# Decoder layer with self-attention, cross-attention and top-2 expert feed-forward

A Trainium2 kernel in raw Bass, and a series of changes to it. Each change is traced through the code, then its result is given.

The kernel walks 64 steps, 32 self-attention and 32 cross-attention, with cross attention six slots behind, and then runs the routed experts in a loop over token tiles. Each engine has its own program in a block: the Tensor engine makes scores, sums and projections, the Scalar engine exponentials and evacuations, the Vector engine maxima, residuals and routing, Pool normalisation and scatters, and SP the loads and layout copies. Group-wide work (projections, transposes, gate logits, positions) is cut into items placed by `FIRST_ITEMS`, `PERIOD`, `LAST` and `TAIL_ITEMS`, which pass through the two PSUM banks `W` under `s_w` and `s_wf`. Normalised tokens with their gate weights go into `pay`, which has two halves by group parity, and Pool scatters them to `routed` by the indices in `dest`. All order between engines comes from counted semaphores.

## The inputs

The reference program's inputs, by name, type and shape:

~~~text
x: float32 [32, 128, 128]
ctx_1024: float32 [32, 77, 128]
L0_attn_Wq: float32 [128, 128]
L0_attn_bq: float32 [128]
L0_attn_Wk: float32 [128, 128]
L0_attn_bk: float32 [128]
L0_attn_Wv: float32 [128, 128]
L0_attn_bv: float32 [128]
L0_attn_Wp: float32 [128, 128]
L0_attn_bp: float32 [128]
L0_xattn_Wq: float32 [128, 128]
L0_xattn_bq: float32 [128]
L0_xattn_Wk: float32 [128, 128]
L0_xattn_bk: float32 [128]
L0_xattn_Wv: float32 [128, 128]
L0_xattn_bv: float32 [128]
L0_xattn_Wo: float32 [128, 128]
L0_xattn_bo: float32 [128]
L0_ffn_Wg: float32 [128, 8]
L0_ffn_bg: float32 [8]
L0_ffn_W1: float32 [8, 128, 512]
L0_ffn_b1: float32 [8, 512]
L0_ffn_W2: float32 [8, 512, 128]
L0_ffn_b2: float32 [8, 128]
L0_ffn_gamma: float32 [128]
L0_ffn_beta: float32 [128]
~~~

## The kernel

This version passes the check below. Parts that the changes do not touch are left out, as marked.

~~~python
import concourse.bass as bass
from concourse import mybir
from contextlib import ExitStack
F32 = mybir.dt.float32
F16 = mybir.dt.float16
BF16 = mybir.dt.bfloat16
I32 = mybir.dt.int32
U32 = mybir.dt.uint32
ALU = mybir.AluOpType
ACT = mybir.ActivationFunctionType
AX = mybir.AxisListType
P = 128
SEQS, L, D, LC = 32, 128, 128, 77
H, HD = 16, 8
GS = 4
NG = SEQS // GS
TOK = GS * L
CTOK = GS * LC
NJ, NB = 4, 4
VW = 32
VG = 16
SCALE = 1.0 / 8.0 ** 0.5
EPS = 1e-5
E, HID = 8, 512
NTOK = SEQS * L
TOPK = 2
HC = HID // P
REGION = NTOK + P
ROUND = 8
NT = -(-((NTOK * TOPK) // P + E - 1) // ROUND) * ROUND
PAYW = D + 2
SPARE = E * REGION
YROWS = TOPK * NTOK
LAG = 6
CTXS = 2
PERIOD = {
    (0, 0): [(1, "k2", -1)],
    (0, 1): [(1, "v2", -1), (3, "x2t", -1)],
    (1, 0): [(0, "q2", -1), (2, "xnt", 1)],
    (1, 1): [(0, "q", 1), (2, "rq", 1)],
    (2, 0): [(0, "k", 1), (2, "rk", 1)],
    (2, 1): [(1, "v", 1), (3, "x3t", -2)],
    (3, 0): [(2, "log", -2)],
    (3, 1): [(1, "pos", -2)],
}
SLOTS = SEQS + LAG
LAST = {SEQS: [(0, "x2t"), (1, "k2"), (2, "q2"), (3, "v2")], SEQS + 1: []}
FIRST_ITEMS = [(name, 0) for name in ("xnt", "q", "rq", "k", "rk", "v")]
class Step:
    def __init__(self, at, slot, cross):
        self.at, self.slot, self.cross = at, slot, cross
        self.seq = slot - LAG if cross else slot
        self.group, self.i = self.seq // GS, self.seq % GS
        self.keys = LC if cross else L
def steps_of():
    out = []
    for slot in range(SLOTS):
        if slot < SEQS:
            out.append(Step(len(out), slot, False))
        if slot >= LAG:
            out.append(Step(len(out), slot, True))
    return out
STEPS = steps_of()
NS = len(STEPS)
SELF_STEP = {st.seq: st.at for st in STEPS if not st.cross}
CROSS_STEP = {st.seq: st.at for st in STEPS if st.cross}
def parts_of(st):
    if not st.cross and st.slot < LAG:
        return (0, 1)
    if st.cross and st.slot >= SEQS:
        return (0, 1)
    return (1,) if st.cross else (0,)
def items_at(st, j):
    out = []
    if st.slot in LAST:
        return [(name, NG - 1) for at, name in LAST[st.slot] if at == j]
    for part in parts_of(st):
        for at, name, ahead in PERIOD[(st.slot % GS, part)]:
            g = st.slot // GS + ahead
            if part == 1 and not st.cross:
                at = NJ - 1
            if part == 0 and st.cross:
                at = 0
            if at == j and 0 <= g < NG:
                out.append((name, g))
    return out
def places(st, slot, part):
    return st.slot // GS if st.slot % GS == slot and part in parts_of(st) else None
ALL_ITEMS = FIRST_ITEMS + [it for st in STEPS for j in range(NJ) for it in items_at(st, j)]
TAIL_ITEMS = [(name, g) for g in range(NG) for name in ("x3t", "log", "pos") if (name, g) not in ALL_ITEMS]
ITEM_NO = {it: n for n, it in enumerate(ALL_ITEMS + TAIL_ITEMS)}
# ... lines 92 to 94 left out
def decoder_layer(nc, x, ctx_t, w_self, b_self, bp, w_cross, b_cross, bo, wg, bg, w1, b1, w2, b2,
# ... lines 96 to 98 left out
    with stack:
        def sb(name, shape, dt=F32):
            return stack.enter_context(nc.sbuf_tensor(name, shape, dt))
        def pb(name, shape, dt=F32):
            return stack.enter_context(nc.psum_tensor(name, shape, dt))
        def sem(name):
            return stack.enter_context(nc.semaphore(name))
        x_rows = x.rearrange("(g i) l d -> l g i d", i=GS)
        out_rows = out.rearrange("s l d -> l s d")
        routed = nc.dram_tensor("routed", (SPARE + P, PAYW), F32, kind="Internal").ap()
        expert_out = nc.dram_tensor("expert_out", (YROWS + P, D), F32, kind="Internal").ap()
        def parts_in_dram(name, width):
            return nc.dram_tensor(name, (2, P, width), F16, kind="Internal").ap()
# ... lines 112 to 140 left out
        RING = 2 * GS
# ... lines 142 to 225 left out
        FC = 4
        CHUNKS = SEQS // FC
# ... lines 228 to 232 left out
        S = [pb(f"S{i}", [P, 512]) for i in range(2)]
        ST = [pb(f"ST{i}", [P, 512]) for i in range(2)]
        AV = pb("AV", [P, 512])
        SM = pb("SM", [P, 512])
        W = [pb(f"W{i}", [P, 512]) for i in range(2)]
        SUM = (S[0], S[1], ST[0], ST[1])
# ... lines 239 to 270 left out
        s_q2hi = sem("s_q2hi")
        s_k2lo = sem("s_k2lo")
        s_q2lo = sem("s_q2lo")
        s_xn1 = sem("s_xn1")
        s_parts = sem("s_parts")
        s_x1 = sem("s_x1")
        s_xn2 = sem("s_xn2")
        s_gap = sem("s_gap")
        s_gexp = sem("s_gexp")
        s_keep = [sem(f"s_keep{i}") for i in range(2)]
        s_edges = sem("s_edges")
        s_pay = sem("s_pay")
        s_rowid = sem("s_rowid")
        s_place = sem("s_place")
        s_last = sem("s_last")
        s_seen = sem("s_seen")
        s_copy = sem("s_copy")
        s_x1c = sem("s_x1c")
        s_none = sem("s_none")
        s_hot = sem("s_hot")
        s_scat = sem("s_scat")
        s_out = sem("s_out")
        s_park = {name: sem(f"s_park_{name}") for name in ("q", "k", "q2", "k2")}
        s_rep = {name: sem(f"s_rep_{name}") for name in ("q", "k", "q2", "k2")}
        def row_tile(p):
            return (p + 1) % NJ
        def sm_count(what, s):
            if what == "maxima":
                return 1 if s == 0 else 4 * s - 2
            c = {"sums": 3, "normed": 4, "projected": 5}[what] + 4 * s
            return c - 1 if s == NS - 1 else c
        def scat_count(g):
            return 16 * (GS * TOPK * (g + 1) + 1)
        def wait_alone(eng, s, value):
            eng.compute_val(value)
            eng.wait_ge(s_ready, 1)
            eng.wait_ge(s, value)
        def expert_turns(eng, turn):
            for i in range(-2, ROUND + 1):
                turn(0, i, lambda k, i=i: i + k >= 0)
            with eng.Fori(1, NT // ROUND - 1) as m:
                for c in range(1, ROUND + 1):
                    turn(m, c, lambda k: True)
            for c in range(1, ROUND + 1):
                turn(NT // ROUND - 1, c, lambda k, c=c: NT - ROUND + c + k < NT)
        def times_gamma(eng, n):
            r3 = xn3all[:, n * FC * D:(n + 1) * FC * D].rearrange("p (s d) -> p s d", d=D)
            eng.tensor_tensor(r3, r3, gammar[:, :].unsqueeze(1).to_broadcast([P, FC, D]), ALU.mult).then_inc(s_gam[n % 2], 1)
        s_wts = sem("s_wts")
        s_cnt = sem("s_cnt")
# ... lines 321 to 346 left out
        FIRST = (
# ... lines 348 to 350 left out
        CONSTS = (
# ... lines 352 to 358 left out
        ) + tuple((bqk2[32 * b:32 * b + 32, :], by_row(b_cross, 3, b)) for b in range(NB)) + tuple(
            (onesr[32 * j:32 * j + 32, :, :], ones_rows[32 * j:32 * j + 32, j, :, :]) for j in range(NJ))
        SET_STEPS = 7
        block = stack.enter_context(nc.Block())
        @block.sync
        def _(sp):
            sp.dma_start(xin[:, :, :], x_rows[:, 0, :, :]).then_inc(s_x, 16)
            for dst, src in FIRST:
                sp.dma_start(dst, src).then_inc(s_first, 16)
            for dst, src in CONSTS:
                sp.dma_start(dst, src).then_inc(s_const, 16)
            sp.dma_start(ctxb[:, :], ctx_t[:, 0:CTOK]).then_inc(s_ctx, 16)
            sp.dma_start(edges[:, :], tile_edge).then_inc(s_edges, 16)
            def weights(e):
                at = slice(e * HID, (e + 1) * HID)
                sp.dma_start(w1s[:, at], w1[e, :, :]).then_inc(s_wts, 16)
                sp.dma_start(w2s[:, at].rearrange("p (c d) -> p c d", d=D),
                             w2[e, :, :].rearrange("(c p) d -> p c d", p=P)).then_inc(s_wts, 16)
            def load_x(g):
                sp.wait_ge(s_xfree, g)
                sp.dma_start(xin[:, :, :], x_rows[:, g, :, :]).then_inc(s_x, 16)
            def load_ctx(g):
                bank, c = item("v2", g - 1)
                sp.wait_ge(s_w[bank], c)
                sp.dma_start(ctxb[:, :], ctx_t[:, g * CTOK:(g + 1) * CTOK]).then_inc(s_ctx, 16)
# ... lines 384 to 391 left out
            def rows_q(g):
                sp.wait_ge(s_parts, 2 * g + 1)
                park("q", q_parts, rpart[:, 0, :, :], g)
                spread("q", q_parts, qs[:, g % 2, :, :], g, True)
            def rows_k(g):
                sp.wait_ge(s_parts, 2 * g + 2)
                park("k", k_parts, rpart[:, 1, :, :], g)
                spread("k", k_parts, ks[:, g % 2, :, :], g, False)
            def rows_q2(g):
                sp.wait_ge(s_q2lo, g + 1)
                park("q2", q2_parts, q2part[:, :, :], g)
                spread("q2", q2_parts, q2s[:, g % 2, :, :], g, True)
            def rows_k2(g):
                sp.wait_ge(s_k2lo, g + 1)
                park("k2", k2_parts, k2part[:, :, :], g)
                spread("k2", k2_parts, k2s[:, g % 2, :, :], g, False)
            def keep(g):
                sp.wait_ge(s_xn2, CROSS_STEP[g * GS + GS - 1] + 1)
                at = slice(g * GS * D, (g + 1) * GS * D)
                sp.dma_start(xn3all[:, at].rearrange("p (i d) -> p i d", d=D), pay[:, g % 2, :, 0, 0:D]).then_inc(s_keep[g % 2], 16)
            rows_q(0)
            load_x(1)
            rows_k(0)
            for e in range(E):
                weights(e)
            for p in range(SLOTS // GS + 1):
                if 0 <= p - 1 < NG:
                    rows_k2(p - 1)
                    if p < NG:
# ... lines 421 to 427 left out
                if 0 <= p - 2 < NG:
                    keep(p - 2)
            sp.wait_ge(s_scat, 16)
            sp.dma_start(routed[SPARE:SPARE + P, :], filler[:, :]).then_inc(s_fill, 16)
            sp.wait_ge(s_cnti, 1)
# ... lines 433 to 435 left out
            sp.wait_ge(s_fill, 16 * (E + 1))
            sp.wait_ge(s_scat, scat_count(NG - 1))
            sp.wait_ge(s_tab, 1)
            def load(m, c):
# ... lines 440 to 462 left out
        def _(pe):
            mm = nc.tensor.matmul
            tr = nc.tensor.transpose
            pe.wait_ge(s_ready, 1)
            pe.wait_ge(s_first, 16 * len(FIRST))
            def heads_of(st, j, b):
                rows = slice(32 * j, 32 * j + 32)
# ... lines 470 to 505 left out
            def values(st, m):
                if m == 0 and st.at:
                    pe.wait_ge(s_ot, st.at)
                pe.wait_ge(s_exp, NJ * st.at + 2 * m + 2)
                v = va2 if st.cross else va
                for second in range(2):
                    for pair in range(2):
                        for j in (2 * m, 2 * m + 1):
                            b, c = 2 * pair + second, 2 * (j % 2) + pair
                            at = VW * (st.i * H + NB * j + b) + VG * (1 - second)
                            last = mm(AV[32 * c:32 * c + 32, m * L:(m + 1) * L], v[0:st.keys, st.group % 2, at:at + VW],
                                      prob[0:st.keys, j, b * L:(b + 1) * L], start=(second == 0), stop=(second == 1))
                last.then_inc(s_av, 1)
            def small(what, st):
                c = sm_count(what, st.at)
                if c > 1:
                    pe.wait_ge(s_smf, c - 1)
                if what == "maxima":
                    pe.wait_ge(s_max, NJ * st.at + NJ)
                    tr(SMb, nmp[:, :, :].rearrange("p j c -> p (j c)"), idb[:, :]).then_inc(s_sm, 1)
                elif what == "sums":
                    pe.wait_ge(s_ot, st.at + 1)
                    for m in range(2):
                        last = tr(SM[:, m * L:(m + 1) * L], ots[:, m * L:(m + 1) * L], idf[:, :])
                    last.then_inc(s_sm, 1)
                elif what == "normed":
                    tr(SM[:, 0:L], onorm[:, :, :].rearrange("p h c -> p (h c)"), idf[:, :]).then_inc(s_sm, 1)
                else:
                    w = wcross[:, 3, :] if st.cross else wself[:, 5, :]
                    mm(SM[:, 0:D], onormt[:, :], w, start=True, stop=True).then_inc(s_sm, 1)
            def work(name, g):
                bank, c = item(name, g)
                w = W[bank]
                if c > 1:
                    pe.wait_ge(s_wf[bank], c - 1)
                if name == "xnt":
                    pe.wait_ge(s_xn1, g * GS + GS)
                    for i in range(GS):
                        last = tr(w[:, i * L:(i + 1) * L], xn1[:, i, :], idf[:, :])
                elif name in ("q", "rq", "k", "rk"):
                    fb, fc = item("xnt", g)
                    pe.wait_ge(s_wf[fb], fc)
                    if g == 0:
                        pe.wait_ge(s_perm, 4)
                    last = mm(w[:, :], wqk[:, ("q", "rq", "k", "rk").index(name), :], xnt[:, :], start=True, stop=True)
                elif name == "v":
                    for i in range(GS):
                        last = mm(w[:, i * D:(i + 1) * D], xnt[:, i * L:(i + 1) * L], wself[:, 4, :], start=True, stop=True)
                elif name == "k2":
                    pe.wait_ge(s_ctx, g * 16 + 16)
                    if g == 0:
                        pe.wait_ge(s_perm, 6)
                    last = mm(w[:, 0:CTOK], wqk2[:, 1, :], ctxb[:, :], start=True, stop=True)
                elif name == "v2":
                    for i in range(GS):
                        last = mm(w[0:LC, i * D:(i + 1) * D], ctxb[:, i * LC:(i + 1) * LC], wcross[:, 2, :],
                                  start=True, stop=True)
                elif name == "x2t":
                    pe.wait_ge(s_xn2, SELF_STEP[g * GS + GS - 1] + 1)
                    for i in range(GS):
                        last = tr(w[:, i * L:(i + 1) * L], xn2[:, (g * GS + i) % RING, :], idf[:, :])
                elif name == "q2":
                    fb, fc = item("x2t", g)
                    pe.wait_ge(s_wf[fb], fc)
                    last = mm(w[:, :], wqk2[:, 0, :], x2t[:, :], start=True, stop=True)
                elif name == "x3t":
                    pe.wait_ge(s_xn2, CROSS_STEP[g * GS + GS - 1] + 1)
                    for i in range(GS):
                        last = tr(w[:, i * L:(i + 1) * L], pay[:, g % 2, i, 0, 0:D], idf[:, :])
                elif name == "log":
                    fb, fc = item("x3t", g)
                    pe.wait_ge(s_wf[fb], fc)
                    for i in range(GS):
                        last = mm(w[:, i * E:(i + 1) * E], xn3t[:, i * L:(i + 1) * L], wgs[:, :], start=True, stop=True)
                else:
                    pe.wait_ge(s_hot, g + 1)
                    pe.wait_ge(s_seen, g + 1)
                    hb = hotb[:, :, :]
                    mm(w[:, 0:GS * E], upperb[:, :], hb.rearrange("p i e -> p (i e)"), start=True, stop=False)
                    for i in range(1, GS):
                        mm(w[:, i * E:GS * E], onesb[:, :], hb[:, 0:GS - i, :].rearrange("p i e -> p (i e)"),
                           start=False, stop=False)
                    for i in range(GS):
                        last = mm(w[:, i * E:(i + 1) * E], onesb[:, :], seenb[:, :], start=False, stop=(i == GS - 1))
                last.then_inc(s_w[bank], 1)
            def step(st, before, after):
                for j in range(NJ):
                    shifted(st, j, beside=after if j < NJ - 1 else None)
                    if before and j < 3:
                        small(("sums", "normed", "projected")[j], before)
                    if j == 2:
                        if after:
                            scores(after, 3)
                        values(st, 0)
                    for name, g in items_at(st, j):
                        work(name, g)
                if after:
                    small("maxima", after)
                values(st, 1)
            for name, g in FIRST_ITEMS:
                work(name, g)
            pe.wait_ge(s_const, 16 * len(CONSTS))
            pe.wait_ge(s_bvb, 2)
            mm(S[0][:, 0:D], bvb[:, 0, :], wself[:, 5, :], start=True, stop=True).then_inc(s_cbp, 1)
            mm(S[1][:, 0:D], bvb[:, 1, :], wcross[:, 3, :], start=True, stop=True).then_inc(s_cbp, 1)
            pe.wait_ge(s_set, SET_STEPS)
            pe.wait_ge(s_cb, 2)
# ... lines 613 to 615 left out
            for st in STEPS:
                step(st, STEPS[st.at - 1] if st.at else None, STEPS[st.at + 1] if st.at + 1 < NS else None)
            for what in ("sums", "normed", "projected"):
                small(what, STEPS[-1])
# ... lines 620 to 633 left out
            def turn(m, c, has):
# ... lines 635 to 637 left out
                if has(2):
                    n, k, r = m * ROUND + c + 2, (c + 2) % 2, (c + 2) % ROUND
                    pe.wait_ge(s_xr[r], (m + (c + 2) // ROUND) * 16 + 16)
                    tr(W[k][:, 0:P], xr[:, r, 0:D], idf[:, :]).then_inc(s_xp, 1)
                if has(1):
# ... lines 643 to 674 left out
        def _(act):
            act.wait_ge(s_ready, 1)
            act.activation(gexp[:, :], half[:, :], ACT.Copy)
            def move(dst, src, s, **kw):
                act.activation(dst, src, ACT.Copy).then_inc(s, 1)
# ... lines 680 to 684 left out
            def small(what, st):
                act.wait_ge(s_sm, sm_count(what, st.at))
                if what == "maxima":
                    move(nmt[:, :], SMb, s_smf)
                else:
                    move(onormt[:, :], SM[:, 0:L], s_smf)
# ... lines 691 to 693 left out
            def high_part(g, k):
                act.wait_ge(s_sum, 2 * g + k + 1)
                if g:
                    act.wait_ge(s_park["q" if k == 0 else "k"], 16 * g)
                act.activation(rpart[:, k, 0, :], ra[:, k, :], ACT.Copy).then_inc(s_rhi, 1)
            def work(name, g):
                bank, c = item(name, g)
                w = W[bank]
                if name in ("q", "rq", "k", "rk", "log", "pos"):
                    return
                act.wait_ge(s_w[bank], c)
                if name == "xnt":
                    move(xnt[:, :], w[:, :], s_wf[bank])
                elif name == "v":
                    move(va[:, g % 2, VG:].rearrange("p (n c) -> p n c", c=VW)[:, :, 0:HD],
                         w[:, :].rearrange("p (n c) -> p n c", c=HD), s_wf[bank])
                elif name == "k2":
                    if g:
                        act.wait_ge(s_park["k2"], 16 * g)
                    act.activation(k2part[:, 0, :], w[:, 0:CTOK], ACT.Identity, bias=bqk2[:, 1:2]).then_inc(s_k2hi, 1)
                elif name == "v2":
                    move(va2[0:LC, g % 2, VG:].rearrange("p (n c) -> p n c", c=VW)[:, :, 0:HD],
                         w[0:LC, :].rearrange("p (n c) -> p n c", c=HD), s_wf[bank])
                elif name == "x2t":
                    move(x2t[:, :], w[:, :], s_wf[bank])
                elif name == "q2":
                    if g:
                        act.wait_ge(s_park["q2"], 16 * g)
                    act.activation(q2part[:, 0, :], w[:, :], ACT.Identity, bias=bqk2[:, 0:1]).then_inc(s_q2hi, 1)
                elif name == "x3t":
                    move(xn3t[:, :], w[:, :], s_wf[bank])
                    act.activation(pay[:, g % 2, :, 1, 0:D], pay[:, g % 2, :, 0, 0:D], ACT.Copy).then_inc(s_copy, 1)
            def gate(g):
                act.wait_ge(s_gap, g + 1)
                act.activation(gexp[:, :], gap[:, :], ACT.Exp).then_inc(s_gexp, 1)
            def step(st, before, after):
                if before:
                    sums_out(before)
                for j in range(NJ):
                    exps(st, j)
                    if j == 1 and before:
                        small("normed", before)
                    for name, g in items_at(st, j):
                        work(name, g)
                    if j == 1 and (p := places(st, 2, 0)) is not None and p + 1 < NG:
                        high_part(p + 1, 0)
                    if j == 2 and (p := places(st, 2, 1)) is not None and p + 1 < NG:
                        high_part(p + 1, 1)
                    if j == 1 and (p := places(st, 3, 1)) is not None and 0 <= p - 2 < NG:
                        gate(p - 2)
                if after:
                    small("maxima", after)
            act.wait_ge(s_first, 16 * len(FIRST))
            for k in range(4):
                act.activation(wqk[:, k, :].rearrange("p (b j d) -> p b j d", b=NB, j=NJ),
                               wself[:, k, :].rearrange("p (j b d) -> p b j d", j=NJ, b=NB), ACT.Copy).then_inc(s_perm, 1)
            for name, g in FIRST_ITEMS:
# ... lines 751 to 753 left out
                if name in ("rq", "rk"):
                    high_part(0, ("rq", "rk").index(name))
            act.wait_ge(s_const, 16 * len(CONSTS))
            for k in range(2):
                act.activation(wqk2[:, k, :].rearrange("p (b j d) -> p b j d", b=NB, j=NJ),
# ... lines 759 to 789 left out
        def _(dve):
            V = nc.vector
            dve.wait_ge(s_ready, 1)
            def bias_rows():
                dve.wait_ge(s_const, 16 * len(CONSTS))
                V.tensor_scalar(bvb[:, 0, :], idf[:, :], 0.0, bself[:, 4:5], ALU.mult, ALU.add).then_inc(s_bvb, 1)
                V.tensor_scalar(bvb[:, 1, :], idf[:, :], 0.0, bcross[:, 2:3], ALU.mult, ALU.add).then_inc(s_bvb, 1)
# ... lines 797 to 799 left out
            def statistics(g):
                dve.wait_ge(s_x, g * 16 + 16)
                for i in range(GS):
                    V.bn_stats(st1[:, i, :], xin[:, i, :]).then_inc(s_raw1, 1)
                dve.wait_ge(s_raw1, g * GS + GS)
                for i in range(GS):
                    V.bn_aggr(mv1[:, i, :], st1[:, i, :]).then_inc(s_st1, 1)
            def normed_group(g):
                dve.wait_ge(s_nrm1, g * 2 + 2)
                for i in range(GS):
                    V.tensor_scalar(xn1[:, i, :], xin[:, i, :], mv1[:, i, 0:1], rs1[:, i:i + 1],
                                    ALU.subtract, ALU.mult).then_inc(s_xn1, 1)
            def maxima(st, p):
                dve.wait_ge(s_S, NJ * st.at + p + 1)
                V.tensor_reduce(nmp[:, row_tile(p), 0:NB], S[p % 2][:, 0:NB * st.keys].rearrange("p (b k) -> p b k", b=NB),
                                AX.X, ALU.max, negate=True).then_inc(s_max, 1)
            def norm_rows(st):
                dve.wait_ge(s_sm, sm_count("sums", st.at))
# ... lines 818 to 843 left out
            def work(name, g):
                bank, c = item(name, g)
                w = W[bank]
                w3 = w[:, :].rearrange("p (i l) -> p i l", i=GS)
                if name in ("q", "rq", "k", "rk"):
                    n = ("q", "rq", "k", "rk").index(name)
                    table, to = (sinb, rb) if n % 2 else (cosb, ra)
                    dve.wait_ge(s_w[bank], c)
                    if n % 2 == 0 and g:
                        dve.wait_ge(s_parts, 2 * (g - 1) + n // 2 + 1)
                    V.scalar_tensor_tensor(
                        to[:, n // 2, :].rearrange("p (i l) -> p i l", i=GS), w3, bqk[:, n:n + 1],
                        table[:, :].unsqueeze(1).to_broadcast([P, GS, L]), ALU.add, ALU.mult).then_inc(s_wf[bank], 1)
                elif name == "k2":
                    dve.wait_ge(s_k2hi, g + 1)
                    V.scalar_tensor_tensor(k2part[:, 1, :], w[:, 0:CTOK], bqk2[:, 1:2], k2part[:, 0, :],
                                           ALU.add, ALU.subtract).then_inc(s_k2lo, 1)
                    dve.wait_ge(s_k2lo, g + 1)
                    V.tensor_copy(free_mark[:, :], half[:, 0:1]).then_inc(s_wf[bank], 1)
                elif name == "q2":
                    dve.wait_ge(s_q2hi, g + 1)
                    V.scalar_tensor_tensor(q2part[:, 1, :], w[:, :], bqk2[:, 0:1], q2part[:, 0, :],
                                           ALU.add, ALU.subtract).then_inc(s_q2lo, 1)
                    dve.wait_ge(s_q2lo, g + 1)
                    V.tensor_copy(free_mark[:, :], half[:, 0:1]).then_inc(s_wf[bank], 1)
                elif name == "log":
                    choose(g, w, bank, c)
                elif name == "pos":
                    place(g, w, bank, c)
            CHOOSE = 2 * GS + 2
            def routed_step(g, n, ins, alone=False, wait=True):
                ins.then_inc(s_route, 1)
                if wait and alone:
# ... lines 877 to 879 left out
            def choose(g, w, bank, c):
# ... lines 881 to 884 left out
                for i in range(GS):
                    routed_step(g, i + 1, V.max(top[:, i, :], lg[:, i, :]), alone=True, wait=(i == GS - 1))
                for i in range(GS):
                    routed_step(g, GS + i + 1, V.max_index(topi[:, i, :], top[:, i, :], lg[:, i, :]), wait=False)
            def mark(g):
                n = 2 * GS
                dve.wait_ge(s_route, g * CHOOSE + n)
                routed_step(g, n + 1, V.tensor_copy(topf[:, :, :], topi[:, :, 0:TOPK]))
                routed_step(g, n + 2, V.tensor_tensor(
                    hot[:, :, :, :], iota8.unsqueeze(1).unsqueeze(1).to_broadcast([P, GS, TOPK, E]),
                    topf[:, :, :].unsqueeze(3).to_broadcast([P, GS, TOPK, E]), ALU.is_equal))
                V.tensor_tensor(hotb[:, :, :], hot[:, :, 0, :], hot[:, :, 1, :], ALU.add).then_inc(s_hot, 1)
                V.tensor_tensor(gap[:, :], top[:, :, 1], top[:, :, 0], ALU.subtract).then_inc(s_gap, 1)
            def place(g, w, bank, c):
                dve.wait_ge(s_w[bank], c)
                V.tensor_tensor(slot[:, :, :], w[:, 0:GS * E].rearrange("p (i e) -> p i e", e=E),
                                ebaser.unsqueeze(1).to_broadcast([P, GS, E]), ALU.add).then_inc(s_wf[bank], 1)
                V.tensor_copy(pay[:, g % 2, :, :, D + 1].bitcast(I32), rowid[:, g * GS:(g + 1) * GS, :]).then_inc(s_rowid, 1)
            def place_last():
                n = 0
                def did(ins):
                    nonlocal n
                    n += 1
                    ins.then_inc(s_last, 1)
                    dve.wait_ge(s_last, n)
                bank, c = item("pos", NG - 1)
                dve.wait_ge(s_wf[bank], c)
                did(V.tensor_tensor(picked[:, :, :, :], hot[:, :, :, :],
                                    slot[:, :, :].unsqueeze(2).to_broadcast([P, GS, TOPK, E]), ALU.mult))
                did(V.tensor_reduce(destf[:, :, :], picked[:, :, :, :], AX.X, ALU.add))
                dve.wait_ge(s_scat, scat_count(NG - 2))
                V.tensor_copy(dest[:, :, :], destf[:, :, :])
                dve.wait_ge(s_gexp, NG)
                did(V.tensor_scalar(gden[:, :], gexp[:, :], 1.0, None, ALU.add))
                did(V.reciprocal(pay[:, (NG - 1) % 2, :, 0, D], gden[:, :]))
                V.tensor_tensor(pay[:, (NG - 1) % 2, :, 1, D], gexp[:, :], pay[:, (NG - 1) % 2, :, 0, D], ALU.mult).then_inc(s_pay, 1)
            def step(st, before, after):
                for j in range(NJ):
                    if after:
                        maxima(after, j)
                    if before and j == 0:
                        norm_rows(before)
                    if before and j == 2:
                        residual(before)
                    if before and j == 3:
                        residual_statistics(before)
                    if j == 1 and (p := places(st, 0, 0)) is not None and p + 1 < NG:
                        statistics(p + 1)
                    if j == 2 and (p := places(st, 0, 1)) is not None and p + 1 < NG:
                        normed_group(p + 1)
                    if j == len(parts_of(st)) - 1 and (p := places(st, 3, 1)) is not None and 0 <= p - 2 < NG:
                        mark(p - 2)
                    for name, g in items_at(st, j):
                        work(name, g)
            statistics(0)
            normed_group(0)
            dve.wait_ge(s_first, 16 * len(FIRST))
            for name, g in FIRST_ITEMS:
                work(name, g)
            bias_rows()
# ... lines 945 to 947 left out
            for st in STEPS:
                step(st, STEPS[st.at - 1] if st.at else None, STEPS[st.at + 1] if st.at + 1 < NS else None)
            norm_rows(STEPS[-1])
            residual(STEPS[-1])
# ... lines 952 to 954 left out
                    mark(g)
                work(name, g)
            place_last()
            nt = 0
            def did(ins):
                nonlocal nt
                ins.then_inc(s_tabs, 1)
                nt += 1
                dve.wait_ge(s_tabs, nt)
            dve.wait_ge(s_edges, 16)
            dve.wait_ge(s_cnt, 1)
            did(V.tensor_copy(counts[:, :], S[0][0:1, 0:E]))
            V.tensor_copy(countsi[:, :], counts[:, :]).then_inc(s_cnti, 1)
            did(V.memset(ones8[:, :], 1.0))
            did(V.tensor_tensor(over[:, :, :], counts[:, :].unsqueeze(2).to_broadcast([1, E, SEQS]),
                                edges[:, 0:SEQS].unsqueeze(1).to_broadcast([1, E, SEQS]), ALU.is_gt))
            did(V.tensor_reduce(tiles[:, 0, :], over[:, :, :], AX.X, ALU.add))
            did(V.tensor_tensor_scan(tiles[:, 1, :], ones8[:, :], tiles[:, 0, :], 0.0, ALU.mult, ALU.add))
            did(V.tensor_scalar(tiles[:, 2, :], tiles[:, 0, :], -float(P), float(REGION), ALU.mult, ALU.add))
            number = edges[:, SEQS:SEQS + NT]
            did(V.tensor_tensor(isof[:, 0, :, :], number.unsqueeze(2).to_broadcast([1, NT, E]),
                                tiles[:, 1, :].unsqueeze(1).to_broadcast([1, NT, E]), ALU.is_ge))
# ... lines 977 to 996 left out
            def turn(m, c, has):
# ... lines 998 to 1009 left out
                if has(0):
                    n, k, r = m * ROUND + c, c % 2, c % ROUND
                    e = expert_of(m, c)
                    dve.wait_ge(s_y, n + 1)
                    V.tensor_tensor(ys[:, k, :], (AV, SM)[k][:, 0:D], b2row[:, bass.ds(e, D)], ALU.add).then_inc(s_ys, 1)
                    dve.wait_ge(s_ys, n + 1)
                    if has(-4):
                        dve.wait_ge(s_sc[c % 4], (m * 2 + c // 4) * 16)
                    V.tensor_scalar(yw[:, c % 4, :], ys[:, k, :], xr[:, r, D:D + 1], None, ALU.mult).then_inc(s_yw, 1)
            expert_turns(dve, turn)
            def chunk_statistics(n):
# ... lines 1021 to 1028 left out
            def chunk_out(n):
# ... lines 1030 to 1036 left out
                dve.wait_ge(s_xb, n + 1)
                V.tensor_tensor(x2all[:, at], xn3all[:, at], x2all[:, at], ALU.add).then_inc(s_fin, 1)
            for n in range(CHUNKS + 2):
                if n < CHUNKS:
# ... lines 1041 to 1044 left out
        def _(pool):
            G = nc.gpsimd
            G.memset(half[:, :], -0.5).then_inc(s_ready, 1)
            pool.wait_ge(s_ready, 1)
            def set_up():
                G.memset(minus1[:, :], -1.0).then_inc(s_set, 1)
# ... lines 1051 to 1057 left out
            def set_up_later():
                pool.dma_start(filler[:, :], fill).then_inc(s_scat, 16)
                G.memset(onesb[:, :], 1.0).then_inc(s_none, 1)
                G.memset(seenb[:, :], 0.0).then_inc(s_none, 1)
                G.memset(seen[:, :], 0.0).then_inc(s_none, 1)
                G.memset(pay[:, :, :, :, :], 0.0).then_inc(s_none, 1)
                pool.wait_ge(s_none, 4)
                G.tensor_copy(seenb[:, :], seen[:, :]).then_inc(s_seen, 1)
# ... lines 1066 to 1082 left out
            def norm_instance(st):
                n = st.at
                mean, var = mv2[:, n % 2, 0:1], mv2[:, n % 2, 1:2]
                pool.wait_ge(s_x1, n + 1)
                G.tensor_scalar(ve2[:, :], var, EPS, None, ALU.add).then_inc(s_nrm2, 1)
                pool.wait_ge(s_nrm2, 2 * n + 1)
                G.tensor_tensor(rs2[:, :], ve2[:, :], half[:, 0:1], ALU.pow).then_inc(s_nrm2, 1)
                pool.wait_ge(s_nrm2, 2 * n + 2)
                if not st.cross:
                    at = st.seq % RING
                    G.tensor_scalar(xn2[:, at, :], x1[:, st.seq % X1S, :], mean, rs2[:, :],
                                    ALU.subtract, ALU.mult).then_inc(s_xn2, 1)
                    G.tensor_tensor(x1c[:, at, :], x1[:, st.seq % X1S, :], ccross[:, :], ALU.add).then_inc(s_x1c, 1)
                else:
                    if st.i == 0:
                        g = st.group
                        if g == 0:
                            pool.wait_ge(s_none, 4)
                        if g >= 2:
                            pool.wait_ge(s_scat, scat_count(g - 2))
                            pool.wait_ge(s_keep[g % 2], 16 * (g // 2))
                    G.tensor_scalar(pay[:, st.group % 2, st.i, 0, 0:D], x2all[:, st.seq * D:(st.seq + 1) * D], mean, rs2[:, :],
                                    ALU.subtract, ALU.mult).then_inc(s_xn2, 1)
            PLACE = 10
            def place_tokens(g):
                n = 0
                def did(ins):
                    nonlocal n
                    n += 1
                    ins.then_inc(s_place, 1)
                    pool.wait_ge(s_place, g * PLACE + n)
                own = pay[:, g % 2, :, :, :]
                pool.wait_ge(s_gexp, g + 1)
                did(G.tensor_scalar(gden[:, :], gexp[:, :], 1.0, None, ALU.add))
# ... lines 1117 to 1122 left out
                did(G.tensor_tensor(gsum[:, :, :], hotb[:, 0:2, :], hotb[:, 2:4, :], ALU.add))
                did(G.tensor_tensor(seen[:, :], seen[:, :], gsum[:, 0, :], ALU.add))
                did(G.tensor_tensor(seen[:, :], seen[:, :], gsum[:, 1, :], ALU.add))
                G.tensor_copy(seenb[:, :], seen[:, :]).then_inc(s_seen, 1)
                did(G.tensor_tensor(picked[:, :, :, :], hot[:, :, :, :],
                                    slot[:, :, :].unsqueeze(2).to_broadcast([P, GS, TOPK, E]), ALU.mult))
                did(G.tensor_tensor(picked[:, :, :, 0:4], picked[:, :, :, 0:4], picked[:, :, :, 4:8], ALU.add))
                did(G.tensor_tensor(picked[:, :, :, 0:2], picked[:, :, :, 0:2], picked[:, :, :, 2:4], ALU.add))
                did(G.tensor_tensor(destf[:, :, :], picked[:, :, :, 0], picked[:, :, :, 1], ALU.add))
                if g:
                    pool.wait_ge(s_scat, scat_count(g - 1))
                G.tensor_copy(dest[:, :, :], destf[:, :, :]).then_inc(s_pay, 1)
                assert n == PLACE
            def scatter(g, some):
                pool.wait_ge(s_pay, g + 1)
                for i in some:
                    for k in range(TOPK):
                        pool.indirect_dma_start(
                            out=routed, out_offset=bass.IndirectOffsetOnAxis(ap=dest[:, i, k:k + 1].bitcast(U32), axis=0),
                            in_=pay[:, g % 2, i, k, :], in_offset=None, bounds_check=SPARE - 1, oob_is_err=False).then_inc(s_scat, 16)
            def step(st, before):
                if (p := places(st, 0, 0)) is not None and p + 1 < NG:
                    norm_group(p + 1)
                if before:
                    norm_instance(before)
                if (p := places(st, 0, 1)) is not None and p + 1 < NG:
                    add_bias(p + 1)
                if (p := places(st, 1, 1)) is not None and p + 1 < NG:
                    turned(p + 1, 0)
                if (p := places(st, 2, 0)) is not None and p + 1 < NG:
                    low_part(p + 1, 0)
                    turned(p + 1, 1)
                if (p := places(st, 2, 1)) is not None and p + 1 < NG:
                    low_part(p + 1, 1)
                if (p := places(st, 3, 1)) is not None and 0 <= p - 2 < NG:
                    place_tokens(p - 2)
                if (p := places(st, 0, 0)) is not None and 0 <= p - 3 < NG:
                    scatter(p - 3, (0, 1))
                if (p := places(st, 0, 1)) is not None and 0 <= p - 3 < NG:
                    scatter(p - 3, (2, 3))
            norm_group(0)
# ... lines 1164 to 1167 left out
            set_up_later()
            pool.wait_ge(s_cb, 2)
            add_bias(0)
            for st in STEPS:
                step(st, STEPS[st.at - 1] if st.at else None)
            norm_instance(STEPS[-1])
            pool.wait_ge(s_copy, NG)
            scatter(NG - 1, range(GS))
            pool.wait_ge(s_x1, NS)
            for k in range(2):
                pool.wait_ge(s_keep[k], 16 * NG // 2)
            pool.wait_ge(s_fill, 16 * (E + 1))
            for n in range(CHUNKS):
                r = x2all[:, n * FC * D:(n + 1) * FC * D].rearrange("p (s d) -> p s d", d=D)
                G.tensor_tensor(r, r, betar[:, :].unsqueeze(1).to_broadcast([P, FC, D]), ALU.add).then_inc(s_xb, 1)
            def turn(m, c, has):
                if has(0):
                    if isinstance(m, int):
                        pool.wait_ge(s_yw, m * ROUND + c + 1)
                    else:
                        wait_alone(pool, s_yw, m * ROUND + c + 1)
                    pool.indirect_dma_start(
                        out=expert_out,
                        out_offset=bass.IndirectOffsetOnAxis(ap=xr[:, c % ROUND, D + 1:D + 2].bitcast(U32), axis=0),
                        in_=yw[:, c % 4, :], in_offset=None, bounds_check=YROWS - 1, oob_is_err=False).then_inc(s_sc[c % 4], 16)
            expert_turns(pool, turn)
            def inverse_deviations(n):
                at = slice(n * FC, (n + 1) * FC)
                pool.wait_ge(s_nmean, n + 1)
                G.tensor_scalar(rsf[:, 1, at], mvf[:, at, 1], EPS, None, ALU.add).then_inc(s_rsf, 1)
# ... lines 1198 to 1207 left out
ARRAYS = ("x", "ctx_t", "w_self", "b_self", "bp", "w_cross", "b_cross", "bo", "wg", "bg", "w1", "b1", "w2", "b2",
# ... lines 1209 to 1261 left out
def kernel(**inputs):
# ... lines 1263 to 1267 left out
    args = [nc.dram_tensor(n, a.shape, _mybir.dt.from_np(a.dtype), kind="ExternalInput").ap() for n, a in arrays.items()]
    args.append(nc.dram_tensor("out", (SEQS, L, D), F32, kind="ExternalOutput").ap())
# ... lines 1270 to 1272 left out
~~~

## The check

Each version is built for the chip and then run in the instruction-level simulator with its race detector on. The run must end, and the outputs must be finite and agree with the reference within bounds. A version can fail by a data race (a PSUM bank conflict among them), a semaphore race, a deadlock, NaN or inf, wrong values, a read of memory that it has not written, or a refusal by the build. The simulator fills memory that was never written with NaN and refuses most reads of bytes that still belong to an earlier tile.

## Change 1, to the kernel above

~~~diff
--- before.py
+++ after.py
@@ -44,7 +44,6 @@
     (3, 1): [(1, "pos", -2)],
 }
 SLOTS = SEQS + LAG
-LAST = {SEQS: [(0, "x2t"), (1, "k2"), (2, "q2"), (3, "v2")], SEQS + 1: []}
 FIRST_ITEMS = [(name, 0) for name in ("xnt", "q", "rq", "k", "rk", "v")]
 class Step:
     def __init__(self, at, slot, cross):
@@ -72,8 +71,6 @@
     return (1,) if st.cross else (0,)
 def items_at(st, j):
     out = []
-    if st.slot in LAST:
-        return [(name, NG - 1) for at, name in LAST[st.slot] if at == j]
     for part in parts_of(st):
         for at, name, ahead in PERIOD[(st.slot % GS, part)]:
             g = st.slot // GS + ahead
@@ -277,8 +274,7 @@
         s_xn2 = sem("s_xn2")
         s_gap = sem("s_gap")
         s_gexp = sem("s_gexp")
-        s_keep = [sem(f"s_keep{i}") for i in range(2)]
-        s_edges = sem("s_edges")
+        s_keep = sem("s_keep")
         s_pay = sem("s_pay")
         s_rowid = sem("s_rowid")
         s_place = sem("s_place")
@@ -301,10 +297,6 @@
             return c - 1 if s == NS - 1 else c
         def scat_count(g):
             return 16 * (GS * TOPK * (g + 1) + 1)
-        def wait_alone(eng, s, value):
-            eng.compute_val(value)
-            eng.wait_ge(s_ready, 1)
-            eng.wait_ge(s, value)
         def expert_turns(eng, turn):
             for i in range(-2, ROUND + 1):
                 turn(0, i, lambda k, i=i: i + k >= 0)
@@ -368,7 +360,7 @@
             for dst, src in CONSTS:
                 sp.dma_start(dst, src).then_inc(s_const, 16)
             sp.dma_start(ctxb[:, :], ctx_t[:, 0:CTOK]).then_inc(s_ctx, 16)
-            sp.dma_start(edges[:, :], tile_edge).then_inc(s_edges, 16)
+            sp.dma_start(edges[:, :], tile_edge).then_inc(s_keep, 16)
             def weights(e):
                 at = slice(e * HID, (e + 1) * HID)
                 sp.dma_start(w1s[:, at], w1[e, :, :]).then_inc(s_wts, 16)
@@ -408,7 +400,7 @@
             def keep(g):
                 sp.wait_ge(s_xn2, CROSS_STEP[g * GS + GS - 1] + 1)
                 at = slice(g * GS * D, (g + 1) * GS * D)
-                sp.dma_start(xn3all[:, at].rearrange("p (i d) -> p i d", d=D), pay[:, g % 2, :, 0, 0:D]).then_inc(s_keep[g % 2], 16)
+                sp.dma_start(xn3all[:, at].rearrange("p (i d) -> p i d", d=D), pay[:, g % 2, :, 0, 0:D]).then_inc(s_keep, 16)
             rows_q(0)
             load_x(1)
             rows_k(0)
@@ -912,7 +904,6 @@
                 did(V.tensor_tensor(picked[:, :, :, :], hot[:, :, :, :],
                                     slot[:, :, :].unsqueeze(2).to_broadcast([P, GS, TOPK, E]), ALU.mult))
                 did(V.tensor_reduce(destf[:, :, :], picked[:, :, :, :], AX.X, ALU.add))
-                dve.wait_ge(s_scat, scat_count(NG - 2))
                 V.tensor_copy(dest[:, :, :], destf[:, :, :])
                 dve.wait_ge(s_gexp, NG)
                 did(V.tensor_scalar(gden[:, :], gexp[:, :], 1.0, None, ALU.add))
@@ -932,7 +923,7 @@
                         statistics(p + 1)
                     if j == 2 and (p := places(st, 0, 1)) is not None and p + 1 < NG:
                         normed_group(p + 1)
-                    if j == len(parts_of(st)) - 1 and (p := places(st, 3, 1)) is not None and 0 <= p - 2 < NG:
+                    if j == 0 and (p := places(st, 3, 1)) is not None and 0 <= p - 2 < NG:
                         mark(p - 2)
                     for name, g in items_at(st, j):
                         work(name, g)
@@ -961,7 +952,6 @@
                 ins.then_inc(s_tabs, 1)
                 nt += 1
                 dve.wait_ge(s_tabs, nt)
-            dve.wait_ge(s_edges, 16)
             dve.wait_ge(s_cnt, 1)
             did(V.tensor_copy(counts[:, :], S[0][0:1, 0:E]))
             V.tensor_copy(countsi[:, :], counts[:, :]).then_inc(s_cnti, 1)
@@ -1100,7 +1090,7 @@
                             pool.wait_ge(s_none, 4)
                         if g >= 2:
                             pool.wait_ge(s_scat, scat_count(g - 2))
-                            pool.wait_ge(s_keep[g % 2], 16 * (g // 2))
+                            pool.wait_ge(s_keep, 16 * g)
                     G.tensor_scalar(pay[:, st.group % 2, st.i, 0, 0:D], x2all[:, st.seq * D:(st.seq + 1) * D], mean, rs2[:, :],
                                     ALU.subtract, ALU.mult).then_inc(s_xn2, 1)
             PLACE = 10
@@ -1129,8 +1119,6 @@
                 did(G.tensor_tensor(picked[:, :, :, 0:4], picked[:, :, :, 0:4], picked[:, :, :, 4:8], ALU.add))
                 did(G.tensor_tensor(picked[:, :, :, 0:2], picked[:, :, :, 0:2], picked[:, :, :, 2:4], ALU.add))
                 did(G.tensor_tensor(destf[:, :, :], picked[:, :, :, 0], picked[:, :, :, 1], ALU.add))
-                if g:
-                    pool.wait_ge(s_scat, scat_count(g - 1))
                 G.tensor_copy(dest[:, :, :], destf[:, :, :]).then_inc(s_pay, 1)
                 assert n == PLACE
             def scatter(g, some):
@@ -1141,10 +1129,10 @@
                             out=routed, out_offset=bass.IndirectOffsetOnAxis(ap=dest[:, i, k:k + 1].bitcast(U32), axis=0),
                             in_=pay[:, g % 2, i, k, :], in_offset=None, bounds_check=SPARE - 1, oob_is_err=False).then_inc(s_scat, 16)
             def step(st, before):
+                if before:
+                    norm_instance(before)
                 if (p := places(st, 0, 0)) is not None and p + 1 < NG:
                     norm_group(p + 1)
-                if before:
-                    norm_instance(before)
                 if (p := places(st, 0, 1)) is not None and p + 1 < NG:
                     add_bias(p + 1)
                 if (p := places(st, 1, 1)) is not None and p + 1 < NG:
@@ -1174,18 +1162,14 @@
             pool.wait_ge(s_copy, NG)
             scatter(NG - 1, range(GS))
             pool.wait_ge(s_x1, NS)
-            for k in range(2):
-                pool.wait_ge(s_keep[k], 16 * NG // 2)
+            pool.wait_ge(s_keep, 16 * NG + 16)
             pool.wait_ge(s_fill, 16 * (E + 1))
             for n in range(CHUNKS):
                 r = x2all[:, n * FC * D:(n + 1) * FC * D].rearrange("p (s d) -> p s d", d=D)
                 G.tensor_tensor(r, r, betar[:, :].unsqueeze(1).to_broadcast([P, FC, D]), ALU.add).then_inc(s_xb, 1)
             def turn(m, c, has):
                 if has(0):
-                    if isinstance(m, int):
-                        pool.wait_ge(s_yw, m * ROUND + c + 1)
-                    else:
-                        wait_alone(pool, s_yw, m * ROUND + c + 1)
+                    pool.wait_ge(s_yw, m * ROUND + c + 1)
                     pool.indirect_dma_start(
                         out=expert_out,
                         out_offset=bass.IndirectOffsetOnAxis(ap=xr[:, c % ROUND, D + 1:D + 2].bitcast(U32), axis=0),
~~~

The change drops `LAST`, folds `s_edges` and the two `s_keep` semaphores into one, removes `wait_alone` and two `s_scat` waits, moves `mark` to `j == 0` and reorders Pool's step. Two things are to be checked: whether each wait on the shared `s_keep` can pass only once the intended DMAs have landed, and whether `choose(g)` precedes `mark(g)` on the Vector engine in every step.

`s_keep` now takes 16 from the `edges` DMA and 16 from each `keep(g)`. Its first use, `pool.wait_ge(s_keep, 16 * g)` with g = 2, stands in Pool's step 24; SP has not waited on `s_keep` between `edges`, `keep(0)` and `keep(1)`, so for the race detector the 32 fixes no pair of them, which is a fault. `choose(g)` precedes `mark(g)` up to slot 31, but in slot 35, step 61, `mark(6)` stands above the `log` item of its own `j`, a second fault.

Step 4 comes before both. There Pool calls `norm_instance(before)` for step 3 first, and `pool.wait_ge(s_x1, n + 1)` asks for 4. Behind it stands `norm_group(2)`.

On the Vector engine step 4 carries both parts, so `normed_group(2)` runs at `j == 2` and waits for `s_nrm1` at 2 * 2 + 2 = 6, the count that Pool's `norm_group(2)` completes. `residual_statistics(before)`, which makes the mean and variance guarded by `s_x1`, follows at `j == 3`. Pool waits for Vector's `j == 3`, Vector waits for Pool's `norm_group(2)`, and neither can move.

Verdict: it deadlocks.

Result: the version deadlocked.

~~~text
DeadlockException: Deadlock detected!
simulate(): machine quiescent with 33 timeline(s) still parked — deadlock:
  core 0 I-10669: parked on SemWait { wait: SyncWait { sync_type: semaphore, id: 125, ant_name: Some("s_nrm1"), wait_mode: sem_ge_imm, wait_value: Some(6), wait_reg: None }, receive_overhead_ns: 7 }
  core 0 I-10670: parked on DeviceAcquire { device: Engine { engine: DVE, component: WAIT_STAGE }, role: OTHER, parts: DeviceParts { mask: 65535, mode: 0 } }
  core 0 I-10671: parked on DeviceAcquire { device: Engine { engine: DVE, component: WAIT_STAGE }, role: OTHER, parts: DeviceParts { mask: 65535, mode: 0 } }
  core 0 I-10672: parked on DeviceAcquire { device: Engine { engine: DVE, component: WAIT_STAGE }, role: OTHER, parts: DeviceParts { mask: 65535, mode: 0 } }
[cut]
~~~

## Change 2, to the kernel above

~~~diff
--- before.py
+++ after.py
@@ -1129,8 +1129,6 @@
                 did(G.tensor_tensor(picked[:, :, :, 0:4], picked[:, :, :, 0:4], picked[:, :, :, 4:8], ALU.add))
                 did(G.tensor_tensor(picked[:, :, :, 0:2], picked[:, :, :, 0:2], picked[:, :, :, 2:4], ALU.add))
                 did(G.tensor_tensor(destf[:, :, :], picked[:, :, :, 0], picked[:, :, :, 1], ALU.add))
-                if g:
-                    pool.wait_ge(s_scat, scat_count(g - 1))
                 G.tensor_copy(dest[:, :, :], destf[:, :, :]).then_inc(s_pay, 1)
                 assert n == PLACE
             def scatter(g, some):
~~~

The change removes, from `place_tokens`, the wait on `s_scat` that stood before the copy of `destf` into `dest`. Two things are to be checked: whether the `s_scat` wait in `norm_instance` places every DMA of `scatter(g - 1)` before that copy for each `g`, and whether the same order holds in the late cross steps that carry both parts.

`scatter(g - 1)` issues eight DMAs that read `dest`, each adding 16 to `s_scat`, in slot 4g + 8. With the filler's 16, `scat_count(g - 1)` = 16 * (8g + 1) is everything issued until `scatter(g)` in slot 4g + 12, so the count is reached only when all have landed. `place_tokens(g)` runs in the cross step of slot 4g + 11. The `st.i == 0` sequence of group g + 1 has its cross step in slot 4g + 10, and Pool's next step calls `norm_instance(before)` for it. That waits for `scat_count(g - 2)` with its own g one higher, which is the removed value: 144 for group 1. The copy into `dest` follows in Pool's program.

From slot 32 on there are no self steps. `place_tokens(6)` falls in step 61, where `before` is step 60, sequence 28, group 7, `st.i == 0`. Pool's `step` calls `norm_instance(before)` above `place_tokens(p - 2)`, so the wait for `scat_count(5)` = 784 comes first; both halves of `scatter(5)` were issued in slot 32. Group 7's `dest` is written in `place_last` behind its own wait.

Verdict: it passes the check.

Result: the version passed the check.

## Change 3, to the kernel above

~~~diff
--- before.py
+++ after.py
@@ -588,6 +588,9 @@
                     for i in range(GS):
                         last = mm(w[:, i * E:(i + 1) * E], onesb[:, :], seenb[:, :], start=False, stop=(i == GS - 1))
                 last.then_inc(s_w[bank], 1)
+            def dense(n):
+                for _ in range(n):
+                    mm(AV[:, 2 * L:4 * L], idb[:, :], onesr[:, 0:2, :].rearrange("p b c -> p (b c)"), start=True, stop=True)
             def step(st, before, after):
                 for j in range(NJ):
                     shifted(st, j, beside=after if j < NJ - 1 else None)
@@ -599,6 +602,7 @@
                         values(st, 0)
                     for name, g in items_at(st, j):
                         work(name, g)
+                    dense(2)
                 if after:
                     small("maxima", after)
                 values(st, 1)
~~~

The change adds a helper `dense`, which issues matmuls into `AV[:, 2 * L:4 * L]`, and calls it twice-sized at the end of each `j` in the Tensor engine's step. Two things are to be checked: whether these writes stay apart from every other engine's reads of the `AV` bank, and whether their `start=True` falls outside any accumulation group that `values` has open.

Each `dense` matmul writes columns 256 to 511 of `AV` on all partitions. At `j == 0` of a step, `small("sums", before)` waits `pe.wait_ge(s_ot, st.at + 1)` for the step before, the same count by which `values(st, 0)` may overwrite the bank. That wait stands above the first `dense(2)`, so `sums_out(before)` has finished with `AV`. Step 0 has no `before` and nothing to read. The next `sums_out` takes this step's sums, whole only after `values(st, 1)`, whose `last.then_inc(s_av, 1)` is queued behind all eight `dense` matmuls. The Trainium skill, page PSUM — Partial Sum Buffer, states that matmuls complete in program order, so no read of the bank overlaps these writes.

Inside one `values` call, four quadrants each get a matmul with `second == 0` that starts and one with `second == 1` that stops. `dense` is called outside `values`, so every group is closed when it starts. Its `start=True` clears status bits, not data: columns 0 to 127 from `values(st, 0)` stay, and `values(st, 1)` opens with its own start.

Verdict: it passes the check.

Result: the version passed the check.

## Change 4, on top of change 2

~~~diff
--- before.py
+++ after.py
@@ -44,7 +44,6 @@
     (3, 1): [(1, "pos", -2)],
 }
 SLOTS = SEQS + LAG
-LAST = {SEQS: [(0, "x2t"), (1, "k2"), (2, "q2"), (3, "v2")], SEQS + 1: []}
 FIRST_ITEMS = [(name, 0) for name in ("xnt", "q", "rq", "k", "rk", "v")]
 class Step:
     def __init__(self, at, slot, cross):
@@ -72,8 +71,6 @@
     return (1,) if st.cross else (0,)
 def items_at(st, j):
     out = []
-    if st.slot in LAST:
-        return [(name, NG - 1) for at, name in LAST[st.slot] if at == j]
     for part in parts_of(st):
         for at, name, ahead in PERIOD[(st.slot % GS, part)]:
             g = st.slot // GS + ahead
@@ -277,8 +274,7 @@
         s_xn2 = sem("s_xn2")
         s_gap = sem("s_gap")
         s_gexp = sem("s_gexp")
-        s_keep = [sem(f"s_keep{i}") for i in range(2)]
-        s_edges = sem("s_edges")
+        s_keep = sem("s_keep")
         s_pay = sem("s_pay")
         s_rowid = sem("s_rowid")
         s_place = sem("s_place")
@@ -368,7 +364,7 @@
             for dst, src in CONSTS:
                 sp.dma_start(dst, src).then_inc(s_const, 16)
             sp.dma_start(ctxb[:, :], ctx_t[:, 0:CTOK]).then_inc(s_ctx, 16)
-            sp.dma_start(edges[:, :], tile_edge).then_inc(s_edges, 16)
+            sp.dma_start(edges[:, :], tile_edge).then_inc(s_keep, 16)
             def weights(e):
                 at = slice(e * HID, (e + 1) * HID)
                 sp.dma_start(w1s[:, at], w1[e, :, :]).then_inc(s_wts, 16)
@@ -408,7 +404,7 @@
             def keep(g):
                 sp.wait_ge(s_xn2, CROSS_STEP[g * GS + GS - 1] + 1)
                 at = slice(g * GS * D, (g + 1) * GS * D)
-                sp.dma_start(xn3all[:, at].rearrange("p (i d) -> p i d", d=D), pay[:, g % 2, :, 0, 0:D]).then_inc(s_keep[g % 2], 16)
+                sp.dma_start(xn3all[:, at].rearrange("p (i d) -> p i d", d=D), pay[:, g % 2, :, 0, 0:D]).then_inc(s_keep, 16)
             rows_q(0)
             load_x(1)
             rows_k(0)
@@ -912,7 +908,6 @@
                 did(V.tensor_tensor(picked[:, :, :, :], hot[:, :, :, :],
                                     slot[:, :, :].unsqueeze(2).to_broadcast([P, GS, TOPK, E]), ALU.mult))
                 did(V.tensor_reduce(destf[:, :, :], picked[:, :, :, :], AX.X, ALU.add))
-                dve.wait_ge(s_scat, scat_count(NG - 2))
                 V.tensor_copy(dest[:, :, :], destf[:, :, :])
                 dve.wait_ge(s_gexp, NG)
                 did(V.tensor_scalar(gden[:, :], gexp[:, :], 1.0, None, ALU.add))
@@ -932,7 +927,7 @@
                         statistics(p + 1)
                     if j == 2 and (p := places(st, 0, 1)) is not None and p + 1 < NG:
                         normed_group(p + 1)
-                    if j == len(parts_of(st)) - 1 and (p := places(st, 3, 1)) is not None and 0 <= p - 2 < NG:
+                    if j == 0 and (p := places(st, 3, 1)) is not None and 0 <= p - 2 < NG:
                         mark(p - 2)
                     for name, g in items_at(st, j):
                         work(name, g)
@@ -961,7 +956,6 @@
                 ins.then_inc(s_tabs, 1)
                 nt += 1
                 dve.wait_ge(s_tabs, nt)
-            dve.wait_ge(s_edges, 16)
             dve.wait_ge(s_cnt, 1)
             did(V.tensor_copy(counts[:, :], S[0][0:1, 0:E]))
             V.tensor_copy(countsi[:, :], counts[:, :]).then_inc(s_cnti, 1)
@@ -1100,7 +1094,7 @@
                             pool.wait_ge(s_none, 4)
                         if g >= 2:
                             pool.wait_ge(s_scat, scat_count(g - 2))
-                            pool.wait_ge(s_keep[g % 2], 16 * (g // 2))
+                            pool.wait_ge(s_keep, 16 * g)
                     G.tensor_scalar(pay[:, st.group % 2, st.i, 0, 0:D], x2all[:, st.seq * D:(st.seq + 1) * D], mean, rs2[:, :],
                                     ALU.subtract, ALU.mult).then_inc(s_xn2, 1)
             PLACE = 10
@@ -1172,8 +1166,7 @@
             pool.wait_ge(s_copy, NG)
             scatter(NG - 1, range(GS))
             pool.wait_ge(s_x1, NS)
-            for k in range(2):
-                pool.wait_ge(s_keep[k], 16 * NG // 2)
+            pool.wait_ge(s_keep, 16 * NG + 16)
             pool.wait_ge(s_fill, 16 * (E + 1))
             for n in range(CHUNKS):
                 r = x2all[:, n * FC * D:(n + 1) * FC * D].rearrange("p (s d) -> p s d", d=D)
~~~

The change drops `LAST`, folds `s_edges` and both `s_keep` semaphores into one, removes the `s_scat` wait in `place_last`, and runs `mark` at `j == 0`. Two things are to be checked: whether `choose(g)` has raised `s_route` before `mark(g)` waits on it in every step, and whether a count on `s_keep` proves that the particular DMAs it stands for have landed.

`choose(g)` adds 8 to `s_route` and `mark(g)` adds 2, so `CHOOSE` is 10. Up to slot 31 `log` sits in the self step and `mark` in the cross step behind it. In slot 35 one cross step carries both parts: `log` of group 6 falls at `j == 0`, below `mark(6)`, which waits for 68 with 60 counted. That would stop Vector in step 61.

`s_keep` gets 16 each from `edges`, `keep(0)` and `keep(1)`, and SP never waits on it between them. In Pool's step 24, for sequence 8, `pool.wait_ge(s_keep, 16 * g)` asks for 32. `keep(1)` itself waits only for `s_xn2` at 22, which Pool has already raised. The Trainium skill, page DMA: Bandwidth & Descriptors, states that a later DMA's completions can fill an earlier one's count. So for the race detector 32 fixes no pair of DMAs.

This is met first: Vector passes step 59 only after `q2` of group 7, whose `x2t` needs `s_xn2` at 57, far beyond Pool's step 24.

Verdict: it fails with a semaphore race.

Result: the version failed with a semaphore race.

~~~text
SemaphoreRace: Pool (I-13531) waits for semaphore $142 s_keep >= 32, which can be met by SP (I-85) (incremented it to 16), SP (I-211) (incremented it to 32) and also by SP (I-211) (incremented it to 32), SP (I-249) (incremented it to 48): on hardware the wait may pass after either.
~~~

## Change 5, on top of change 3

~~~diff
--- before.py
+++ after.py
@@ -37,8 +37,8 @@
     (0, 0): [(1, "k2", -1)],
     (0, 1): [(1, "v2", -1), (3, "x2t", -1)],
     (1, 0): [(0, "q2", -1), (2, "xnt", 1)],
-    (1, 1): [(0, "q", 1), (2, "rq", 1)],
-    (2, 0): [(0, "k", 1), (2, "rk", 1)],
+    (1, 1): [(2, "q", 1), (2, "rq", 1), (2, "k", 1), (2, "rk", 1)],
+    (2, 0): [],
     (2, 1): [(1, "v", 1), (3, "x3t", -2)],
     (3, 0): [(2, "log", -2)],
     (3, 1): [(1, "pos", -2)],
@@ -602,7 +602,6 @@
                         values(st, 0)
                     for name, g in items_at(st, j):
                         work(name, g)
-                    dense(2)
                 if after:
                     small("maxima", after)
                 values(st, 1)
~~~

The change gathers the items `q`, `rq`, `k` and `rk` of a group into one place of `PERIOD` and removes the call of `dense`. Two things are to be checked: whether the `s_w` and `s_wf` handshakes on `W` let all four items run within one `j` without a circular wait, and whether `ra` and `rb` are free of earlier readers when rewritten.

Each of the four items is one matmul raising `s_w` and one `scalar_tensor_tensor` raising `s_wf`, and both engines walk `items_at(st, j)` in one order. `pe.wait_ge(s_wf[bank], c - 1)` asks only that the bank's earlier items were consumed, by Vector or, for items such as `xnt`, by Scalar. To reach the items at `j == 2`, Vector needs `maxima(after, 2)` and `residual(before)`; the Tensor engine issues those scores and `small("projected", before)` above its items. In slots 1 and 5 the items fall at `j == 3`, where `maxima(after, 3)` needs `scores(after, 3)`, issued at `j == 2`. `xnt` stands at `j == 2` of the slot's self step, ahead of all four. No wait closes a circle.

`q` and `rq` write index 0 of `ra` and `rb`, `k` and `rk` index 1. `k` of group g waits for `s_parts` at 2g, the count on which `rows_k(g - 1)` parks the finished parts, so the old sums are used up; `rk` follows `k` in Vector's queue. From group 2 on, Pool calls `low_part(g - 1, 1)` in slot 4g - 6, and the items come in slot 4g - 3. Group 1's count is what `rows_k(0)` takes. The removed `dense` calls raised no semaphore.

Verdict: it passes the check.

Result: the version passed the check.

## Change 6, to the kernel above

~~~diff
--- before.py
+++ after.py
@@ -932,7 +932,7 @@
                         statistics(p + 1)
                     if j == 2 and (p := places(st, 0, 1)) is not None and p + 1 < NG:
                         normed_group(p + 1)
-                    if j == len(parts_of(st)) - 1 and (p := places(st, 3, 1)) is not None and 0 <= p - 2 < NG:
+                    if j == 0 and (p := places(st, 3, 1)) is not None and 0 <= p - 2 < NG:
                         mark(p - 2)
                     for name, g in items_at(st, j):
                         work(name, g)
~~~

The change makes the Vector engine call `mark(p - 2)` at `j == 0` instead of at `j == len(parts_of(st)) - 1`. Two things are to be checked: whether `hot`, `hotb` and `gap` have no pending reader from the previous group when `mark` writes them, and whether the `s_route` count that `mark` awaits is always produced by a `choose` earlier in the Vector engine's order.

`hot`, `hotb` and `gap` are written in `mark(g)` only below `dve.wait_ge(s_route, g * CHOOSE + n)`. For groups 0 to 5 the call falls in the cross steps of slots 11 to 31, where `parts_of` is `(1,)` and `len(parts_of(st)) - 1` is already 0, so nothing moves there. Only group 6, in slot 35, moves, and it writes nothing until that wait passes; no reader of group 5 is disturbed by the earlier call.

`choose(g)` makes eight `routed_step` calls and `mark(g)` two, each adding 1 to `s_route`. Slot 35 is step 61, a cross step with parts `(0, 1)`. `PERIOD[(3, 0)]` yields `log` for group 35 // 4 - 2 = 6, and `if part == 0 and st.cross:` sets it to `j == 0`. In Vector's loop `mark(p - 2)` stands above `for name, g in items_at(st, j):`. At `j == 0`, `mark(6)` therefore waits for 6 * 10 + 8 = 68 while six groups have made 60. The missing eight come from `choose(6)`, behind the wait in the same program. Vector stops; Pool then lacks step 60's `residual_statistics` from `j == 3`, and the others follow.

Verdict: it deadlocks.

Result: the version deadlocked.

~~~text
DeadlockException: Deadlock detected!
simulate(): machine quiescent with 20 timeline(s) still parked — deadlock:
  core 0 I-12162: parked on SemWait { wait: SyncWait { sync_type: semaphore, id: 131, ant_name: Some("s_route"), wait_mode: sem_ge_imm, wait_value: Some(68), wait_reg: None }, receive_overhead_ns: 7 }
  core 0 I-12164: parked on DeviceAcquire { device: Engine { engine: DVE, component: WAIT_STAGE }, role: OTHER, parts: DeviceParts { mask: 65535, mode: 0 } }
  core 0 I-12166: parked on DeviceAcquire { device: Engine { engine: DVE, component: WAIT_STAGE }, role: OTHER, parts: DeviceParts { mask: 65535, mode: 0 } }
  core 0 I-12167: parked on DeviceAcquire { device: Engine { engine: DVE, component: WAIT_STAGE }, role: OTHER, parts: DeviceParts { mask: 65535, mode: 0 } }
[cut]
~~~

## Change 7, on top of change 5

~~~diff
--- before.py
+++ after.py
@@ -602,6 +602,7 @@
                         values(st, 0)
                     for name, g in items_at(st, j):
                         work(name, g)
+                    dense(2)
                 if after:
                     small("maxima", after)
                 values(st, 1)
~~~

The change puts a `dense(2)` call back at the end of each `j` in the Tensor engine's step, beside the regrouped `q`, `rq`, `k` and `rk` items. Two things are to be checked: whether `dense` clears no `AV` bits that an unfinished group in `values` still needs, and whether the `s_ot` and `s_av` waits keep its writes apart from `sums_out` reading `AV`.

`values(st, m)` issues eight matmuls: with `second == 0` one start in each of four quadrants, with `second == 1` one stop in each. At `j == 2`, `values(st, 0)` returns, then the items write only `W`, then `dense(2)` follows; `values(st, 1)` comes after the loop. No `AV` group is open at any `dense` call. Its start covers the whole bank on four quadrants, but it clears bits and leaves columns 0 to 127 as `values(st, 0)` wrote them, and `values(st, 1)` sets its own bits by `start=(second == 0)`.

The call at `j == 0` stands below `small("sums", before)`, which waits for `s_ot` at `before.at + 1`; that count lets the transposes read `ots`, the copy of the previous sums, so `sums_out(before)` has left the bank. The regrouped items change nothing above this wait. For this step, the second `s_av` count comes with the last matmul of `values(st, 1)`, queued behind the eighth `dense` matmul. The Trainium skill, page TensorE: Matmul & The Clock Gate, states that matmuls finish in program order, so the sums that `sums_out` takes are complete only after all `dense` writes.

Verdict: it passes the check.

Result: the version passed the check.
